# Final phase (projection of the summed messages, residual add, layer norm, store): split into four chunks of tiles and pipelined across the engines

A Trainium2 kernel in raw Bass, reviewed for correctness before it was run.

## The reference

~~~python
import numpy as np
import jax
import jax.numpy as jnp
def _softmax(x, axis=-1):
    return jax.nn.softmax(x, axis=axis)
def _gelu(x):
    return jax.nn.gelu(x, approximate=True)
def _silu(x):
    return jax.nn.silu(x)
def _sigmoid(x):
    return jax.nn.sigmoid(x)
def _layernorm(x, axis=-1, eps=1e-05):
    m = jnp.mean(x, axis=axis, keepdims=True)
    v = jnp.var(x, axis=axis, keepdims=True)
    return (x - m) / jnp.sqrt(v + eps)
def _scatter_add(tgt, idx, src, axis=0):
    return tgt.at[idx].add(src)
def _segment_sum(src, seg, n):
    return jax.ops.segment_sum(src, seg, n)
kernel_name = 'mk_gnn_resnorm_d1_gnn_r8_a45830'
def setup_inputs(seed: int=0):
    np.random.seed(seed)
    _w = jnp.asarray
    def _rec_inputs():
        import jax
        import jax.numpy as jnp
        _gk = jax.random.key(seed)
        x = -0.000202 + 1 * jax.random.normal(jax.random.fold_in(_gk, 1), (6250, 128), jnp.float32)
        src = jax.random.randint(jax.random.fold_in(_gk, 2), (200000,), 0, 6250, jnp.int32)
        dst = jax.random.randint(jax.random.fold_in(_gk, 3), (200000,), 0, 6250, jnp.int32)
        _o = jnp.argsort(dst, stable=True)
        src = src[_o]
        dst = dst[_o]
        edge_type_3 = jax.random.randint(jax.random.fold_in(_gk, 12), (200000,), 0, 3, jnp.int32)
        return (x, src, dst, edge_type_3)
    x, src, dst, edge_type_3 = _rec_inputs()
    def _L0_gnn_setup():
        import jax, jax.numpy as jnp
        import numpy as np
        N_NODES = 6250
        N_EDGES = 37500
        INPUT_DIM = 128
        HIDDEN_DIM = 256
        NUM_HEADS = 8
        HEAD_DIM = HIDDEN_DIM // NUM_HEADS
        NUM_EDGE_TYPES = 3
        key = jax.random.key(seed)
        ks = jax.random.split(key, 12)
        s_in = 1.0 / np.sqrt(INPUT_DIM)
        s_hid = 1.0 / np.sqrt(HIDDEN_DIM)
        return {'node_features': jax.random.normal(ks[0], (N_NODES, INPUT_DIM), jnp.float32), 'edges': jax.random.randint(ks[1], (N_EDGES, 2), 0, N_NODES), 'edge_types': jax.random.randint(ks[2], (N_EDGES,), 0, NUM_EDGE_TYPES), 'Wq': jax.random.normal(ks[3], (HIDDEN_DIM, INPUT_DIM), jnp.float32) * s_in, 'bq': jax.random.normal(ks[4], (HIDDEN_DIM,), jnp.float32) * s_in, 'Wk': jax.random.normal(ks[5], (HIDDEN_DIM, INPUT_DIM), jnp.float32) * s_in, 'bk': jax.random.normal(ks[6], (HIDDEN_DIM,), jnp.float32) * s_in, 'Wv': jax.random.normal(ks[7], (HIDDEN_DIM, INPUT_DIM), jnp.float32) * s_in, 'bv': jax.random.normal(ks[8], (HIDDEN_DIM,), jnp.float32) * s_in, 'edge_emb': jax.random.normal(ks[9], (NUM_EDGE_TYPES, HIDDEN_DIM), jnp.float32), 'Wo': jax.random.normal(ks[10], (INPUT_DIM, HIDDEN_DIM), jnp.float32) * s_hid, 'bo': jax.random.normal(ks[11], (INPUT_DIM,), jnp.float32) * s_hid}
    _L0_gnn_all = _L0_gnn_setup()
    _L0_gnn_in = {k: v for k, v in _L0_gnn_all.items() if k in ('Wq', 'bq', 'Wk', 'bk', 'Wv', 'bv', 'edge_emb', 'Wo', 'bo')}
    del _L0_gnn_all
    return {'x': x, 'src': src, 'dst': dst, 'edge_type_3': edge_type_3, 'L0_gnn_Wq': _L0_gnn_in['Wq'], 'L0_gnn_bq': _L0_gnn_in['bq'], 'L0_gnn_Wk': _L0_gnn_in['Wk'], 'L0_gnn_bk': _L0_gnn_in['bk'], 'L0_gnn_Wv': _L0_gnn_in['Wv'], 'L0_gnn_bv': _L0_gnn_in['bv'], 'L0_gnn_edge_emb': _L0_gnn_in['edge_emb'], 'L0_gnn_Wo': _L0_gnn_in['Wo'], 'L0_gnn_bo': _L0_gnn_in['bo']}
def reference(x, src, dst, edge_type_3, L0_gnn_Wq, L0_gnn_bq, L0_gnn_Wk, L0_gnn_bk, L0_gnn_Wv, L0_gnn_bv, L0_gnn_edge_emb, L0_gnn_Wo, L0_gnn_bo):
    import jax
    import jax.numpy as jnp
    def _L0_gnn_ref(node_features, edges, edge_types, Wq, bq, Wk, bk, Wv, bv, edge_emb, Wo, bo):
        import jax, jax.numpy as jnp
        import numpy as np
        N_NODES = 6250
        N_EDGES = 37500
        INPUT_DIM = 128
        HIDDEN_DIM = 256
        NUM_HEADS = 8
        HEAD_DIM = HIDDEN_DIM // NUM_HEADS
        NUM_EDGE_TYPES = 3
        Q = (node_features @ Wq.T + bq).reshape(-1, NUM_HEADS, HEAD_DIM)
        K = (node_features @ Wk.T + bk).reshape(-1, NUM_HEADS, HEAD_DIM)
        V = (node_features @ Wv.T + bv).reshape(-1, NUM_HEADS, HEAD_DIM)
        src = edges[:, 0]
        tgt = edges[:, 1]
        scale = 1.0 / jnp.sqrt(jnp.float32(HEAD_DIM))
        scores = jnp.einsum('ehd,egd->ehg', Q[src], K[tgt]) * scale
        attn = jax.nn.softmax(scores, axis=-1)
        msg = jnp.einsum('ehg,egd->ehd', attn, V[tgt]).reshape(-1, HIDDEN_DIM)
        msg = msg + edge_emb[edge_types]
        out_e = msg @ Wo.T + bo
        messages = jax.ops.segment_sum(out_e, src, num_segments=N_NODES)
        return messages
    edge_index_t = jnp.stack([src, dst], axis=1)
    x = _layernorm(x + _L0_gnn_ref(x, edge_index_t, edge_type_3, L0_gnn_Wq, L0_gnn_bq, L0_gnn_Wk, L0_gnn_bk, L0_gnn_Wv, L0_gnn_bv, L0_gnn_edge_emb, L0_gnn_Wo, L0_gnn_bo), axis=-1)
    return x
_drawn_inputs = setup_inputs
def setup_inputs(seed=0):
    import zlib
    import numpy as np
    out = dict(_drawn_inputs(seed))
    spreads = {}
    factors = {'L0_gnn_bq': 5.462, 'L0_gnn_bk': 5.102}
    for name, (base, spread) in spreads.items():
        noise = np.random.default_rng([zlib.crc32(name.encode()), seed]).standard_normal(out[name].shape)
        drawn = base * np.exp(spread * noise) if base else spread * noise
        out[name] = jnp.asarray(drawn.astype(out[name].dtype))
    for name, factor in factors.items():
        out[name] = (out[name] * factor).astype(out[name].dtype)
    return out
~~~

## The kernel before

This version passed the check below.

Parts that the change does not touch are left out, as marked.

~~~python
import numpy as np
import concourse.bass as bass
from concourse import mybir
from contextlib import ExitStack
FP32 = mybir.dt.float32
BF16 = mybir.dt.bfloat16
I32 = mybir.dt.int32
U32 = mybir.dt.uint32
ALU = mybir.AluOpType
ACT = mybir.ActivationFunctionType
AX = mybir.AxisListType
P = 128
N = 6250
E = 200000
D = 128
HD = 256
H = 8
DH = HD // H
KINDS = 3
NT = -(-N // P)
TAIL = N - (NT - 1) * P
EPS = 1e-5
SCALE = 1.0 / float(np.sqrt(np.float32(DH)))
GT = 16
GROUPS = 2 * (-(-E // (2 * GT * P)))
ET = GROUPS * GT
EFULL = E // P
HI = NT + 1
PADKEY = NT * P + P - 1
KCOLS = KINDS * NT
SLOTS = 8
BLOCKS = (E + (SLOTS - 1) * N) // SLOTS
NS = -(-BLOCKS // P)
TPS = SLOTS
SUP = P * SLOTS
BT = 4
RB = 8
BPT = 4
TROWS = N + P
def build(nc, x, src, dst, kind, wq, bq, wk, bk, wv, bv, emb, wo, bo, out):
    with ExitStack() as ctx:
        def sb(name, shape, dt=FP32, c=ctx):
            return c.enter_context(nc.sbuf_tensor(name, shape, dt))
        def sem(name):
            return ctx.enter_context(nc.semaphore(name))
        q_tab = nc.dram_tensor("q_tab", [NT * P, HD], FP32).ap()
        kv_tab = nc.dram_tensor("kv_tab", [NT * P, 2 * HD], FP32).ap()
        key_rows = nc.dram_tensor("key_rows", [ET, P], I32).ap()
        rec = nc.dram_tensor("rec", [NS * SUP, 2], I32).ap()
        sums = nc.dram_tensor("sums", [TROWS, HD], FP32).ap()
# ... lines 51 to 72 left out
        DCH = sem("DCH")
        pass_sp, pass_pool, pass_pe = sem("pass_sp"), sem("pass_pool"), sem("pass_pe")
        with ExitStack() as c1:
# ... lines 76 to 88 left out
            CH = -(-ET // P)
            REM = ET - (CH - 1) * P
            FR = EFULL - (CH - 1) * P
# ... lines 92 to 103 left out
            pt = c1.enter_context(nc.psum_tensor("pt", [P, 2, 512], FP32))
            pw = pt[:, :, :].rearrange("p a b -> p (a b)")
            px = c1.enter_context(nc.psum_tensor("px", [P, 512], FP32))
            pq = c1.enter_context(nc.psum_tensor("pq", [P, 2, 2, 512], FP32))
            hist = c1.enter_context(nc.psum_tensor("hist", [P, 512], FP32))
            HALF = 3 * HD // 2
            ACT_TILES = 7
# ... lines 111 to 124 left out
            def _(sp):
                for i, w in enumerate((wq, wk, wv)):
                    sp.dma_start(wl[:, 2 * i:2 * i + 2, :], w.rearrange("(c p) f -> p c f", p=P)).then_inc(weights_in, 16)
                sp.dma_start(wol[:, :], wo).then_inc(weights_in, 16)
                sp.dma_start(bob[:, :], bo.unsqueeze(0).to_broadcast([P, D])).then_inc(bias_in, 16)
                sp.wait_ge(pads1, 3)
                for r, a in zip(raw, (src, dst, kind)):
                    sp.dma_start(r[:, 0:CH - 1, :], a[0:(CH - 1) * P * P].rearrange("(c q e) -> q c e", q=P, e=P)).then_inc(edges_in, 16)
                    sp.dma_start(r[0:FR, CH - 1, :], a[(CH - 1) * P * P:EFULL * P].rearrange("(q e) -> q e", e=P)).then_inc(edges_in, 16)
                    sp.dma_start(r[FR:FR + 1, CH - 1, 0:E - EFULL * P], a[EFULL * P:E].unsqueeze(0)).then_inc(edges_in, 16)
                for i, b in enumerate((bq, bk, bv)):
                    sp.dma_start(bias[:, i * HD:(i + 1) * HD], b.unsqueeze(0).to_broadcast([P, HD])).then_inc(bias_in, 16)
                def load_x(t, par, rows):
                    sp.dma_start(xin[0:rows, par, :], x[bass.ds(t * P, rows), :]).then_inc(x_in[par], 16)
                def store_qkv(t, par):
                    sp.wait_ge(qkv_copied, t + 1)
                    sp.sem_inc(pass_sp, 1)
                    sp.dma_start(q_tab[bass.ds(t * P, P), :], qkv[:, par, 0:HD]).then_inc(qkv_out[par], 16)
                    sp.dma_start(kv_tab[bass.ds(t * P, P), :], qkv[:, par, HD:]).then_inc(qkv_out[par], 16)
                sp.wait_ge(pads_set, 1)
                load_x(0, 0, P)
# ... lines 146 to 148 left out
                sp.dma_start(key_rows[(CH - 1) * P:ET, :], raw[0][0:REM, CH - 1, :]).then_inc(rows_out, 16)
                def tile(t, par, rows=P):
                    sp.wait_ge(x_turned, t - 1)
                    sp.sem_inc(pass_sp, 1)
# ... lines 153 to 184 left out
            def _(act):
# ... lines 186 to 190 left out
                act.dma_start(sums[0:nfull * P, :].rearrange("(t p) d -> p t d", p=P),
                              zero[:, :].unsqueeze(1).to_broadcast([P, nfull, HD])).then_inc(inits_out, 16)
                act.dma_start(sums[nfull * P:TROWS, :], zero[0:TROWS - nfull * P, :]).then_inc(inits_out, 16)
                def copy_qkv(t, par):
                    act.wait_ge(qkv_done, t + 1)
                    if not isinstance(t, int) or t >= 2:
                        act.wait_ge(qkv_out[par], 32 * (t // 2) if isinstance(t, int) else 16 * (t - par))
                    act.activation(qkv[:, par, :].rearrange("p (c n) -> p c n", c=2), pq[:, par, :, 0:HALF], ACT.Copy)\
                       .then_inc(qkv_copied, 1)
                def onehot(g, par):
# ... lines 201 to 209 left out
                    match(ACT_TILES - 1).then_inc(act_onehots, 1)
                def tile(t, par):
                    for j in range(2):
                        onehot(2 * t + j, j)
                    act.wait_ge(x_turned, t + 1)
                    if not isinstance(t, int) or t >= 2:
                        act.wait_ge(qkv_done, t - 1)
                    act.activation(xt[:, par, :], px[:, 0:P], ACT.Copy).then_inc(xt_copied, 1)
                    if not isinstance(t, int) or t >= 2:
                        copy_qkv(t - 2, par)
# ... lines 220 to 229 left out
            def _(pe):
# ... lines 231 to 239 left out
                pe.wait_ge(wo_copied, 1)
                pe.wait_ge(emb_in, 16 * KINDS)
                for k in range(KINDS):
                    for c in range(2):
# ... lines 244 to 258 left out
                def count(g, par):
# ... lines 260 to 264 left out
                    last.then_inc(counted, 1)
                def project(t, par):
                    pe.wait_ge(xt_copied, t + 1)
                    if not isinstance(t, int) or t >= 2:
# ... lines 269 to 273 left out
                    last.then_inc(qkv_done, 1)
                def tile(t, par):
                    pe.wait_ge(x_in[par], 16 * (t // 2 + 1) if isinstance(t, int) else 8 * (t - par) + 16)
                    if not isinstance(t, int) or t >= 1:
                        pe.wait_ge(xt_copied, t)
# ... lines 279 to 290 left out
                pe.wait_ge(row_tot, 1)
                pe.matmul(pt[:, 0, 0:1], above[:, :], scan[:, NT - 1:NT], start=True, stop=True).then_inc(prefixed, 1)
            @block.vector
            def _(dve):
                chain = [0]
                def link(ins):
                    chain[0] += 1
                    ins.then_inc(DCH, 1)
                    dve.wait_ge(DCH, chain[0])
                for r, pad in zip(raw, (PADKEY, PADKEY, KINDS)):
                    dve.memset(r[:, CH - 1, :], pad).then_inc(pads1, 1)
# ... lines 302 to 351 left out
                dve.sem_clear(DCH)
                def onehot(g, par, first):
                    if not first:
                        dve.wait_ge(counted, g - 1)
                    dve.tensor_copy(win[:, par, 0, :], lo_c[:, bass.ds(g * GT, GT)]).then_inc(windows, 1)
                    dve.tensor_copy(win[:, par, 1, :], cid_c[:, bass.ds(g * GT, GT)]).then_inc(DCH, 1)
                    dve.wait_ge(DCH, par + 1)
                    for k in range(GT):
                        if k >= ACT_TILES:
# ... lines 361 to 386 left out
        with ExitStack() as c2:
# ... lines 388 to 405 left out
            free_slot = c2.enter_context(nc.psum_tensor("free_slot", [P, 512], FP32))
            look = c2.enter_context(nc.psum_tensor("look", [P, 4, 512], FP32))
# ... lines 408 to 414 left out
            def _(sp):
                def load(g, par, first):
                    if not first:
                        sp.wait_ge(krow_read, g - 1)
                        sp.sem_inc(pass_sp, 1)
                    sp.dma_start(krow[:, par, :], key_rows[bass.ds(g * GT, GT), :].rearrange("t e -> (t e)")
                                 .unsqueeze(0).to_broadcast([P, GT * P])).then_inc(krow_in[par], 16)
                load(0, 0, True)
                load(1, 1, True)
# ... lines 424 to 427 left out
            def _(gp):
                def scatter(g, par):
                    gp.wait_ge(placed, g + 1)
                    gp.sem_inc(pass_pool, 1)
                    for k in range(GT):
                        gp.indirect_dma_start(out=rec, out_offset=bass.IndirectOffsetOnAxis(ap=place[:, par, k:k + 1].bitcast(U32), axis=0),
                                              in_=recs[:, par, k, :], in_offset=None, bounds_check=NS * SUP - 1,
                                              oob_is_err=False).then_inc(scattered[par], 16)
                with gp.Fori(0, GROUPS // 2) as i:
                    for par in range(2):
# ... lines 438 to 441 left out
            def _(act):
                def snap(t, k, first):
                    act.wait_ge(tallied, t + 1)
                    if not first:
                        act.wait_ge(looked, t - 1)
                    act.activation(taken[:, k % 2, :], free_slot[:, 0:HI], ACT.Copy).then_inc(snapped, 1)
                def distance(g, t, par, k):
                    if k == 0:
                        act.wait_ge(lows, g + 1)
                    act.activation(far[:, k % 4, :], lrow[:, par, k * P:(k + 1) * P], ACT.Square,
                                   bias=neg_part[:, 0:1]).then_inc(distant, 1)
                def match(t, par, k, first):
                    act.wait_ge(distant, t + 1)
                    if not first:
                        act.wait_ge(looked, t - 2 * GT + 1)
                    act.activation(oh_t[:, par, k, :], far[:, k % 4, :], ACT.Relu, scale=-1.0, bias=1.0).then_inc(turned_t, 1)
                def tile(g, t, k, par, first, snaps, last):
                    if snaps:
                        snap(t - GT, k, first)
# ... lines 461 to 477 left out
            def _(pe):
                pe.matmul(free_slot[:, 0:HI], ident[:, :], first_slot[:, :], start=True, stop=False,
                          skip_group_check=True).then_inc(tallied, 1)
                def tile(g, t, par, k, first):
                    if k == 0:
                        pe.wait_ge(ohs, g + 1)
                    pe.wait_ge(snapped, t + 1)
                    pe.matmul(free_slot[:, 0:HI], oh_e[:, par, k, :], oh_h[:, par, k, :], start=False, stop=False,
                              skip_group_check=True).then_inc(tallied, 1)
                    if not first:
                        pe.wait_ge(selected, t - 3)
                    pe.wait_ge(turned_t, t + 1)
                    pe.matmul(look[:, k % 4, 0:HI], oh_t[:, par, k, :], taken[:, k % 2, :], start=True,
                              stop=True).then_inc(looked, 1)
                for k in range(2 * GT):
                    tile(k // GT, k, k // GT, k % GT, k < 4)
# ... lines 494 to 497 left out
            def _(dve):
                chain = [0]
                def link(ins):
                    chain[0] += 1
                    ins.then_inc(DCH, 1)
                    dve.wait_ge(DCH, chain[0])
                def step(g, par, do_oh, do_sel, gs=None, early=False):
                    q = 1 - par
                    if do_oh:
                        for n, a in enumerate((key_c, dst_c, lo_c, hi_c)):
                            last = dve.tensor_copy(win2[:, par, n, :], a[:, bass.ds(g * GT, GT)])
                        link(last)
                        dve.wait_ge(krow_in[par], 16 * (g // 2 + 1) if isinstance(g, int) else 8 * (g - par) + 16)
                        if not isinstance(g, int) or g >= 2:
                            dve.wait_ge(distant, (g - 1) * GT)
                        dve.tensor_scalar(lrow[:, par, :], krow[:, par, :], P - 1, None, ALU.bitwise_and).then_inc(lows, 1)
                    for k in range(GT):
                        if do_oh:
# ... lines 516 to 529 left out
                    if do_sel:
                        dve.wait_ge(selected, gs * GT + GT)
                        link(dve.tensor_tensor(sl[:, :], base[:, q, :], within[:, q, :], ALU.add))
                        if not early:
                            dve.wait_ge(scattered[q], (GT * 16) * (gs // 2) if isinstance(gs, int) else (GT * 8) * (gs - q))
                        link(dve.tensor_copy(sli[:, 0, :], sl[:, :]))
                        link(dve.tensor_scalar(sli[:, 1, :], sli[:, 0, :], 31, 3, ALU.bitwise_and, ALU.logical_shift_left))
# ... lines 537 to 554 left out
        with ExitStack() as c3:
# ... lines 556 to 586 left out
            ps = c3.enter_context(nc.psum_tensor("ps", [P, 2, BT * HD], FP32))
            po = c3.enter_context(nc.psum_tensor("po", [P, 2, 512], FP32))
            pt = c3.enter_context(nc.psum_tensor("pgat", [P, 512], FP32))
            pmix = c3.enter_context(nc.psum_tensor("pmix", [P, 512], FP32))
# ... lines 591 to 601 left out
            ADD_LAG = 6
            block = c3.enter_context(nc.Block())
            PEEL = 8
            LOOPS = (PEEL // 4, (NS - 2) // 4)
            TAIL_S = LOOPS[1] * 4
            def has(s, lag):
                return not isinstance(s, int) or 0 <= s - lag < NS
            def uses(s, k, ring, n):
                return n * (s // ring + 1) if isinstance(s, int) else n // ring * (s - k) + n
            @block.sync
            def _(sp):
                def load(s, k):
# ... lines 614 to 618 left out
                    sp.dma_start(slot_rec[:, k, :, :].rearrange("p j f -> p (j f)"),
                                 rec[bass.ds(s * SUP, SUP), :].rearrange("(p j) f -> p (j f)", p=P)).then_inc(rec_in[k], 16)
                    view = rec[bass.ds(s * SUP, SUP), 1].rearrange("(q b o j) -> q b o j", q=4, b=BPT, o=SLOTS)[:, :, 0, :]
                    with nc.allow_non_contiguous_dma(reason="one source a block"):
                        for q in range(4):
                            sp.dma_start(blk_src[32 * q:32 * q + 32, k, :],
                                         view[q].rearrange("b j -> j b").unsqueeze(2)).then_inc(rec_in[k], 16)
                for s in range(PEEL):
                    load(s, s % 4)
# ... lines 628 to 633 left out
            def _(gp):
                def body(s, k):
                    par = k % 2
                    if has(s, 0):
# ... lines 638 to 642 left out
                        gp.indirect_dma_start(out=qg[:, par, :], out_offset=None, in_=q_tab,
                                              in_offset=bass.IndirectOffsetOnAxis(ap=blk_src[:, k, :].bitcast(U32), axis=0),
                                              bounds_check=N - 1, oob_is_err=False).then_inc(q_in[par], 16)
                        for b in range(2):
                            r = 2 * k + b
# ... lines 648 to 650 left out
                            for i in range(BT):
                                gp.indirect_dma_start(out=kv[:, r, i, :], out_offset=None, in_=kv_tab,
                                                      in_offset=bass.IndirectOffsetOnAxis(
                                                          ap=slot_rec[:, k, BT * b + i, 0:1].bitcast(U32), axis=0),
                                                      bounds_check=N - 1, oob_is_err=False).then_inc(kv_in[r], 16)
                    if has(s, ADD_LAG):
                        d = s - ADD_LAG
# ... lines 658 to 662 left out
                        gp.indirect_dma_start(out=sums, out_offset=bass.IndirectOffsetOnAxis(
                                                  ap=row_i[:, (k - ADD_LAG) % 4, :].bitcast(U32), axis=0),
                                              in_=summed[:, (k - ADD_LAG) % 2, :], in_offset=None, bounds_check=TROWS - 1,
                                              oob_is_err=True, compute_op=ALU.add).then_inc(added, 16)
                gp.wait_ge(kv_clear, 1)
                gp.sem_inc(pass_pool, 1)
# ... lines 669 to 741 left out
            def _(pe):
# ... lines 743 to 777 left out
                def body(s, k):
# ... lines 779 to 787 left out
                    if has(s, 4):
                        pe.matmul(psum_b, same[:, k, :], mt[:, par, :], start=True, stop=True).then_inc(blocks_summed, 1)
                    if has(s, 1):
                        pe.wait_ge(src_floated, s)
                        pe.matmul(prow, src_f[:, 1 - par, :].to_broadcast([P, P]), perm[:, :], start=True, stop=True)
                        pe.matmul(pcol, perm[:, :], src_f[:, 1 - par, :], start=True, stop=True).then_inc(src_rowed, 1)
                    if has(s, 1):
                        gather(2 * s - 1, 1)
# ... lines 796 to 811 left out
            def _(dve):
                chain = [0]
                def tick(ins):
                    chain[0] += 1
                    ins.then_inc(DCH, 1)
                    return chain[0]
                def link(ins):
                    dve.wait_ge(DCH, tick(ins))
                dve.memset(qg[:, :, :], 0.0)
                dve.memset(kv[:, 0:4, :, :].rearrange("p a b c -> p (a b c)"), 0.0).then_inc(kv_clear, 1)
                dve.memset(qd[:, :, :, :, :].rearrange("p a j q c -> p (a j q c)"), 0.0)
                dve.tensor_scalar(group_i[:, 0:1], part_i[:, :], 2, None, ALU.logical_shift_right)
                link(dve.tensor_scalar(group_i[:, 1:2], part_i[:, :], BPT - 1, None, ALU.bitwise_and))
                link(dve.tensor_copy(group_f[:, :], group_i[:, :]))
                dve.tensor_scalar(take[:, :], iota_row[:, 0:BPT], group_f[:, 1:2], None, ALU.is_equal)
                link(dve.memset(gather_h[:, :, :].rearrange("p i c -> p (i c)"), 0.0))
                for i in range(BT):
                    last = dve.tensor_scalar(gather_h[:, i, :].rearrange("p (q i h) -> p q i h", q=4, i=BT)[:, :, i, :],
                                             iota_row[:, 0:4 * H].rearrange("p (q h) -> p q h", q=4), group_f[:, 0:1], None, ALU.is_equal)
                link(last)
                dve.tensor_copy(take_s[:, :, :], take[:, :].unsqueeze(2).to_broadcast([P, BPT, SLOTS]))
                dve.memset(ad[:, :, :, :, :].rearrange("p a j q c -> p (a j q c)"), 0.0).then_inc(kv_clear, 1)
                dve.sem_clear(DCH)
                chain[0] = 0
                def turn_k(s, k, b):
                    r = 2 * k + b
                    n = 2 * s + b
                    dve.wait_ge(kv_in[r], uses(s, k, 4, 64))
                    if not isinstance(n, int) or n >= 2:
                        dve.wait_ge(scored, n - 1)
                    dve.transpose(kt[:, b, :].rearrange("p (i c) -> p i c", i=BT), kv[:, r, :, 0:HD]).then_inc(k_turned, 1)
# ... lines 843 to 848 left out
                def period(s, k, b):
                    par = k % 2
                    n = 2 * s + b
                    now = has(s, 0)
                    old = has(s, 1) if b == 0 else has(s, 0)
                    new = has(s, 0) if b == 0 else has(s, -1)
                    w_par = par if b == 1 else 1 - par
                    ahead = (k + 1) % 4
                    def attention(i):
                        return dve.tensor_tensor(at[:, 1 - b, i, :, :].rearrange("p g (h b) -> p g h b", h=H),
                                                 ex[:, 1 - b, :, H * i:H * i + H].unsqueeze(3).to_broadcast([P, H, H, BPT]),
                                                 rm[:, i, :, :].unsqueeze(1).to_broadcast([P, H, H, BPT]), ALU.mult)
                    if b == 1 and has(s, -2):
                        turn_q(s + 2, par)
# ... lines 863 to 865 left out
                    if new:
                        dve.wait_ge(scored, n + 2)
                        to, at_ps = (a[:, 1 - b, 2 * HD:].rearrange("p (m c) -> p m c", c=BPT * SLOTS) for a in (own_sc, ps))
                        dve.tensor_tensor(to, at_ps, take_s[:, :, :].rearrange("p b o -> p (b o)").unsqueeze(1)
                                          .to_broadcast([P, 2 * H, BPT * SLOTS]), ALU.mult).then_inc(picked_dve, 1)
                    if now:
                        dve.wait_ge(t_turned, n + 1)
                        most = tick(dve.tensor_reduce(mx[:, :], se[:, b, :, :].rearrange("p g c -> p c g"), AX.X, ALU.max))
                    if old:
                        dve.wait_ge(exped, n)
                        summed_up = tick(dve.tensor_reduce(den[:, :], ex[:, 1 - b, :, :].rearrange("p g c -> p c g"), AX.X, ALU.add))
                    if now:
                        dve.wait_ge(DCH, most)
                        dve.tensor_tensor(se[:, b, :, :], se[:, b, :, :], mx[:, :].unsqueeze(1).to_broadcast([P, H, BT * H]),
                                          ALU.subtract).then_inc(shifted, 1)
                    if old:
                        dve.wait_ge(DCH, summed_up)
                        inverted = tick(dve.reciprocal(den[:, :], den[:, :]))
                    if b == 0 and has(s, -1):
                        if has(s, 1):
                            dve.wait_ge(src_rowed, s)
                        dve.tensor_copy(src_f[:, 1 - par, :], blk_src[:, ahead, :]).then_inc(src_floated, 1)
                        valid_set = tick(dve.tensor_scalar(valid[:, :], slot_rec[:, ahead, :, 0], float(N), None, ALU.is_lt))
                    if b == 1 and now:
                        dve.wait_ge(src_rowed, s + 1)
                        if has(s, 4):
                            dve.wait_ge(blocks_summed, s - 3)
                        column = tick(dve.tensor_copy(src_b[:, :], pcol))
                    if old:
                        dve.wait_ge(DCH, inverted)
                        weights = tick(dve.tensor_tensor(rm[:, :, :, :],
                                                         den[:, :].rearrange("p (i h) -> p i h", h=H).unsqueeze(3).to_broadcast([P, BT, H, BPT]),
                                                         mask[:, w_par, BT * (1 - b):BT * (1 - b) + BT, :].unsqueeze(2)
                                                         .to_broadcast([P, BT, H, BPT]), ALU.mult))
                    if b == 0 and has(s, -1):
                        turn_k(s + 1, ahead, 1)
                    if b == 1 and has(s, -2):
                        turn_k(s + 2, (k + 2) % 4, 0)
                    if b == 1 and now:
                        dve.wait_ge(DCH, column)
                        dve.tensor_scalar(same[:, k, :], prow, src_b[:, :], None, ALU.is_equal)
                        dve.tensor_scalar(keep[:, 1:2], src_b[:, :], float(N), None, ALU.is_lt)
                        dve.tensor_tensor(row_f[:, :], src_b[:, :], trash[:, :], ALU.subtract)
                        earlier = tick(dve.scalar_tensor_tensor(junk3[:, :], prow, src_b[:, :], below[:, :], ALU.is_equal,
                                                                ALU.mult, accum_out=early_n[:, :]))
                    if old:
                        dve.wait_ge(DCH, weights)
                        if not isinstance(n, int) or n >= 3:
                            dve.wait_ge(spread, 2 * n - 4)
                        attention(0)
                    if b == 0 and has(s, -1):
                        dve.wait_ge(DCH, valid_set)
                        tick(dve.tensor_tensor(mask[:, 1 - par, :, :], valid[:, :].unsqueeze(2).to_broadcast([P, TPS, BPT]),
                                               own[:, :].unsqueeze(1).to_broadcast([P, TPS, BPT]), ALU.mult))
                    if b == 1 and now:
                        dve.wait_ge(DCH, earlier)
                        kept = tick(dve.scalar_tensor_tensor(keep[:, 0:1], early_n[:, :], 0.0, keep[:, 1:2], ALU.is_equal, ALU.mult))
                    if old:
                        attention(1).then_inc(weighed, 1)
                    if b == 1 and now:
                        dve.wait_ge(DCH, kept)
                        row = tick(dve.scalar_tensor_tensor(row_f[:, :], row_f[:, :], keep[:, 0:1], trash[:, :], ALU.mult, ALU.add))
                    if old:
                        attention(2)
                        attention(3).then_inc(weighed, 1)
                    if b == 1 and now:
                        dve.wait_ge(DCH, row)
                        if has(s, 4):
                            dve.wait_ge(added, 16 * (s - 3))
                        dve.tensor_copy(row_i[:, k, :], row_f[:, :]).then_inc(same_built, 1)
                    if b == 0 and has(s, 2):
                        dve.wait_ge(valued, 2 * s - 2)
                        if has(s, 4):
                            dve.wait_ge(blocks_summed, s - 3)
                        dve.transpose(mt[:, par, :], po[:, par, 0:HD].rearrange("p (r h b) -> p h r b", r=TPS, h=H))\
                           .then_inc(m_turned, 1)
                    if b == 1 and has(s, 3):
                        dve.wait_ge(blocks_summed, s - 2)
                        if has(s, 5):
                            dve.wait_ge(added, 16 * (s - 4))
                        dve.tensor_copy(summed[:, 1 - par, :], psum_b).then_inc(summed_copied, 1)
                def body(s, k):
                    period(s, k, 0)
                    period(s, k, 1)
                    if chain[0]:
                        dve.wait_ge(DCH, chain[0])
                        dve.sem_clear(DCH)
                        chain[0] = 0
                for s in range(-2, PEEL):
                    body(s, s % 4)
                with dve.Fori(*LOOPS) as i:
                    for k in range(4):
                        body(4 * i + k, k)
                for s in range(TAIL_S, NS + 3):
                    body(s, s % 4)
        with ExitStack() as c4:
            RING = 4
            xs = sb("xs", [P, NT, D], FP32, c4)
            sq = kv[:, :, :, :].rearrange("p a b c -> p (a b c)")[:, 0:NT * D].rearrange("p (t d) -> p t d", d=D)
            ms = sb("ms", [P, RING, HD], FP32, c4)
            mst = sb("mst", [P, 2, HD], FP32, c4)
            stat = sb("stat", [P, 3, NT], FP32, c4)
            pt4 = c4.enter_context(nc.psum_tensor("pt4", [P, 2, 512], FP32))
            py4 = c4.enter_context(nc.psum_tensor("py4", [P, 2, 512], FP32))
            x_all, steps, squared, rooted, y_out = sem("x_all"), sem("steps"), sem("squared"), sem("rooted"), sem("y_out")
            centred, cleared, varied = sem("centred"), sem("cleared"), sem("varied")
            ms_in = [sem(f"ms_in{i}") for i in range(RING)]
            ms_turned, mst_copied, out_done, x_added = sem("ms_turned"), sem("mst_copied"), sem("out_done"), sem("x_added")
            block = c4.enter_context(nc.Block())
            @block.sync
            def _(sp):
                def load(t, r):
                    sp.dma_start(ms[:, r, :], sums[bass.ds(t * P, P), :]).then_inc(ms_in[r], 16)
                for r in range(RING):
                    load(r, r)
                sp.wait_ge(cleared, 1)
                sp.dma_start(xs[:, 0:NT - 1, :], x[0:(NT - 1) * P, :].rearrange("(t p) d -> p t d", p=P)).then_inc(x_all, 16)
                sp.dma_start(xs[0:TAIL, NT - 1, :], x[(NT - 1) * P:N, :]).then_inc(x_all, 16)
                with sp.Fori(1, NT // RING) as i:
                    for r in range(RING):
                        sp.wait_ge(ms_turned, RING * i + r - 3)
                        sp.sem_inc(pass_sp, 1)
                        load(RING * i + r, r)
                sp.wait_ge(ms_turned, NT - RING)
                load(NT - 1, 0)
                sp.wait_ge(steps, 1)
                sp.dma_start(out[0:(NT - 1) * P, :].rearrange("(t p) d -> p t d", p=P), xs[:, 0:NT - 1, :]).then_inc(y_out, 16)
                sp.dma_start(out[(NT - 1) * P:N, :], xs[0:TAIL, NT - 1, :]).then_inc(y_out, 16)
                sp.wait_ge(y_out, 32)
            @block.tensor
            def _(pe):
                def tile(t, r, uses_r, first):
                    k = r % 2
                    pe.wait_ge(ms_in[r], 16 * uses_r)
                    for c in range(2):
                        last = pe.transpose(pt4[:, k, c * P:(c + 1) * P], ms[:, r, c * P:(c + 1) * P], ident[:, :])
                    last.then_inc(ms_turned, 1)
                    pe.wait_ge(mst_copied, t + 1)
                    if not first:
                        pe.wait_ge(x_added, t - 1)
                    for c in range(2):
                        last = pe.matmul(py4[:, k, 0:D], mst[:, k, c * P:(c + 1) * P], wot[:, c, :], start=(c == 0), stop=(c == 1))
                    last.then_inc(out_done, 1)
                for r in range(RING):
                    tile(r, r, 1, r < 2)
                with pe.Fori(1, NT // RING) as i:
                    for r in range(RING):
                        tile(RING * i + r, r, i + 1, False)
                tile(NT - 1, 0, NT // RING + 1, False)
            @block.scalar
            def _(act):
                def tile(t, k, first):
                    act.wait_ge(ms_turned, t + 1)
                    if not first:
                        act.wait_ge(out_done, t - 1)
                    act.activation(mst[:, k, :], pt4[:, k, 0:HD], ACT.Copy).then_inc(mst_copied, 1)
                tile(0, 0, True)
                tile(1, 1, True)
                with act.Fori(1, NT // 2) as i:
                    for k in range(2):
                        tile(2 * i + k, k, False)
                tile(NT - 1, 0, False)
                act.wait_ge(centred, 1)
                act.activation(sq, xs[:, :, :], ACT.Square).then_inc(squared, 1)
                act.wait_ge(varied, 1)
                act.activation(stat[:, 1, :], stat[:, 0, :], ACT.Sqrt).then_inc(rooted, 1)
            @block.vector
            def _(dve):
                chain = [0]
                def link(ins):
                    chain[0] += 1
                    ins.then_inc(DCH, 1)
                    dve.wait_ge(DCH, chain[0])
                def per_row(a):
                    return a.unsqueeze(2).to_broadcast([P, NT, D])
                dve.memset(xs[:, NT - 1, :], 0.0).then_inc(cleared, 1)
                dve.wait_ge(x_all, 32)
                for k in range(KINDS):
                    for t in range(NT):
                        last = dve.scalar_tensor_tensor(xs[:, t, :], kindw[:, k, :], counts[:, k, t:t + 1], xs[:, t, :], ALU.mult, ALU.add)
                    link(last)
                def add(t, k):
                    dve.wait_ge(out_done, t + 1)
                    dve.tensor_tensor(xs[:, bass.ds(t, 1), :].rearrange("p a d -> p (a d)"), py4[:, k, 0:D],
                                      xs[:, bass.ds(t, 1), :].rearrange("p a d -> p (a d)"), ALU.add).then_inc(x_added, 1)
                with dve.Fori(0, NT // 2) as i:
                    for k in range(2):
                        add(2 * i + k, k)
                add(NT - 1, 0)
                dve.wait_ge(x_added, NT)
                link(dve.tensor_reduce(stat[:, 2, :], xs[:, :, :], AX.X, ALU.add))
                link(dve.tensor_scalar(stat[:, 2, :], stat[:, 2, :], 1.0 / D, None, ALU.mult))
                dve.tensor_tensor(xs[:, :, :], xs[:, :, :], per_row(stat[:, 2, :]), ALU.subtract).then_inc(centred, 1)
                dve.wait_ge(squared, 1)
                link(dve.tensor_reduce(stat[:, 2, :], sq, AX.X, ALU.add))
                dve.tensor_scalar(stat[:, 0, :], stat[:, 2, :], 1.0 / D, EPS, ALU.mult, ALU.add).then_inc(varied, 1)
                dve.wait_ge(rooted, 1)
                link(dve.reciprocal(stat[:, 2, :], stat[:, 1, :]))
                dve.tensor_tensor(xs[:, :, :], xs[:, :, :], per_row(stat[:, 2, :]), ALU.mult).then_inc(steps, 1)
_INS = ["x", "src", "dst", "edge_type_3", "L0_gnn_Wq", "L0_gnn_bq", "L0_gnn_Wk", "L0_gnn_bk", "L0_gnn_Wv", "L0_gnn_bv",
        "L0_gnn_edge_emb", "L0_gnn_Wo", "L0_gnn_bo"]
def kernel(**inputs):
    import numpy as _np
    import concourse.bacc as _bacc
    from concourse import mybir as _mybir
    from concourse.bass_utils import run_bass_kernel_spmd as _run
    nc = _bacc.Bacc("TRN2", target_bir_lowering=False, num_devices=1)
    arrays, args = {}, []
    for name in _INS:
        a = _np.ascontiguousarray(inputs[name])
        arrays[f"in_{name}_dram"] = a
        args.append(nc.dram_tensor(f"in_{name}_dram", a.shape, _mybir.dt.from_np(a.dtype), kind="ExternalInput").ap())
    args.append(nc.dram_tensor("out_0_dram", (N, D), _mybir.dt.float32, kind="ExternalOutput").ap())
    build(nc, *args)
    r = _run(nc, [arrays], core_ids=[0])
    return r.results[0]["out_0_dram"]
~~~

## The change

The last phase used to load all of x, add every projected tile, and only then normalise and store the whole array. The change splits the 49 tiles into four chunks, each with its own load semaphore, and runs the mean, square, variance, root and scaling of a finished chunk while later tiles are still being projected. The tensor engine transposes tile t+1 before it projects tile t, so the scalar engine's PSUM copy is hidden. The vector engine staggers the three edge-kind additions over neighbouring tiles, so that it rarely waits on its own previous result.

~~~diff
--- before.py
+++ after.py
@@ -966,103 +966,130 @@
             mst = sb("mst", [P, 2, HD], FP32, c4)
             stat = sb("stat", [P, 3, NT], FP32, c4)
             pt4 = c4.enter_context(nc.psum_tensor("pt4", [P, 2, 512], FP32))
             py4 = c4.enter_context(nc.psum_tensor("py4", [P, 2, 512], FP32))
-            x_all, steps, squared, rooted, y_out = sem("x_all"), sem("steps"), sem("squared"), sem("rooted"), sem("y_out")
+            steps, squared, rooted, y_out = sem("steps"), sem("squared"), sem("rooted"), sem("y_out")
             centred, cleared, varied = sem("centred"), sem("cleared"), sem("varied")
             ms_in = [sem(f"ms_in{i}") for i in range(RING)]
             ms_turned, mst_copied, out_done, x_added = sem("ms_turned"), sem("mst_copied"), sem("out_done"), sem("x_added")
+            CHUNKS = 4
+            edge = [c * NT // CHUNKS for c in range(CHUNKS + 1)]
+            xs_in = [sem(f"xs_in{c}") for c in range(CHUNKS)]
             block = c4.enter_context(nc.Block())
+            def after(t, lag):
+                return [c for c in range(CHUNKS) if min(edge[c + 1] + lag, NT - 1) == t]
             @block.sync
             def _(sp):
                 def load(t, r):
                     sp.dma_start(ms[:, r, :], sums[bass.ds(t * P, P), :]).then_inc(ms_in[r], 16)
+                def rows(a, c, hi):
+                    return a[edge[c] * P:hi * P, :].rearrange("(t p) d -> p t d", p=P)
                 for r in range(RING):
                     load(r, r)
+                for c in range(CHUNKS):
+                    hi = min(edge[c + 1], NT - 1)
+                    sp.dma_start(xs[:, edge[c]:hi, :], rows(x, c, hi)).then_inc(xs_in[c], 16)
                 sp.wait_ge(cleared, 1)
-                sp.dma_start(xs[:, 0:NT - 1, :], x[0:(NT - 1) * P, :].rearrange("(t p) d -> p t d", p=P)).then_inc(x_all, 16)
-                sp.dma_start(xs[0:TAIL, NT - 1, :], x[(NT - 1) * P:N, :]).then_inc(x_all, 16)
+                sp.dma_start(xs[0:TAIL, NT - 1, :], x[(NT - 1) * P:N, :]).then_inc(xs_in[CHUNKS - 1], 16)
                 with sp.Fori(1, NT // RING) as i:
                     for r in range(RING):
                         sp.wait_ge(ms_turned, RING * i + r - 3)
                         sp.sem_inc(pass_sp, 1)
                         load(RING * i + r, r)
                 sp.wait_ge(ms_turned, NT - RING)
                 load(NT - 1, 0)
-                sp.wait_ge(steps, 1)
-                sp.dma_start(out[0:(NT - 1) * P, :].rearrange("(t p) d -> p t d", p=P), xs[:, 0:NT - 1, :]).then_inc(y_out, 16)
+                for c in range(CHUNKS):
+                    hi = min(edge[c + 1], NT - 1)
+                    sp.wait_ge(steps, c + 1)
+                    sp.dma_start(rows(out, c, hi), xs[:, edge[c]:hi, :]).then_inc(y_out, 16)
                 sp.dma_start(out[(NT - 1) * P:N, :], xs[0:TAIL, NT - 1, :]).then_inc(y_out, 16)
-                sp.wait_ge(y_out, 32)
+                sp.wait_ge(y_out, 16 * (CHUNKS + 1))
             @block.tensor
             def _(pe):
-                def tile(t, r, uses_r, first):
+                def turn(t, r, uses_r, first):
                     k = r % 2
                     pe.wait_ge(ms_in[r], 16 * uses_r)
+                    if not first:
+                        pe.wait_ge(mst_copied, t - 1)
                     for c in range(2):
                         last = pe.transpose(pt4[:, k, c * P:(c + 1) * P], ms[:, r, c * P:(c + 1) * P], ident[:, :])
                     last.then_inc(ms_turned, 1)
+                def project(t, k, first):
                     pe.wait_ge(mst_copied, t + 1)
                     if not first:
                         pe.wait_ge(x_added, t - 1)
                     for c in range(2):
                         last = pe.matmul(py4[:, k, 0:D], mst[:, k, c * P:(c + 1) * P], wot[:, c, :], start=(c == 0), stop=(c == 1))
                     last.then_inc(out_done, 1)
-                for r in range(RING):
-                    tile(r, r, 1, r < 2)
+                turn(0, 0, 1, True)
+                for t in range(RING):
+                    turn(t + 1, (t + 1) % RING, (t + 1) // RING + 1, t < 1)
+                    project(t, t % 2, t < 2)
                 with pe.Fori(1, NT // RING) as i:
                     for r in range(RING):
-                        tile(RING * i + r, r, i + 1, False)
-                tile(NT - 1, 0, NT // RING + 1, False)
+                        turn(RING * i + r + 1, (r + 1) % RING, i + 1 + (r + 1) // RING, False)
+                        project(RING * i + r, r % 2, False)
+                project(NT - 1, 0, False)
             @block.scalar
             def _(act):
-                def tile(t, k, first):
+                for t in range(NT):
                     act.wait_ge(ms_turned, t + 1)
-                    if not first:
+                    if t >= 2:
                         act.wait_ge(out_done, t - 1)
-                    act.activation(mst[:, k, :], pt4[:, k, 0:HD], ACT.Copy).then_inc(mst_copied, 1)
-                tile(0, 0, True)
-                tile(1, 1, True)
-                with act.Fori(1, NT // 2) as i:
-                    for k in range(2):
-                        tile(2 * i + k, k, False)
-                tile(NT - 1, 0, False)
-                act.wait_ge(centred, 1)
-                act.activation(sq, xs[:, :, :], ACT.Square).then_inc(squared, 1)
-                act.wait_ge(varied, 1)
-                act.activation(stat[:, 1, :], stat[:, 0, :], ACT.Sqrt).then_inc(rooted, 1)
+                    act.activation(mst[:, t % 2, :], pt4[:, t % 2, 0:HD], ACT.Copy).then_inc(mst_copied, 1)
+                    for c in range(CHUNKS):
+                        tiles = slice(edge[c], edge[c + 1])
+                        if c in after(t, 4):
+                            act.wait_ge(centred, c + 1)
+                            act.activation(sq[:, tiles, :], xs[:, tiles, :], ACT.Square).then_inc(squared, 1)
+                        if c in after(t, 8):
+                            act.wait_ge(varied, c + 1)
+                            act.activation(stat[:, 1, tiles], stat[:, 0, tiles], ACT.Sqrt).then_inc(rooted, 1)
             @block.vector
             def _(dve):
                 chain = [0]
-                def link(ins):
+                def tick(ins):
                     chain[0] += 1
                     ins.then_inc(DCH, 1)
-                    dve.wait_ge(DCH, chain[0])
-                def per_row(a):
-                    return a.unsqueeze(2).to_broadcast([P, NT, D])
+                    return chain[0]
+                def link(ins):
+                    dve.wait_ge(DCH, tick(ins))
+                def per_row(c):
+                    return stat[:, 2, edge[c]:edge[c + 1]].unsqueeze(2).to_broadcast([P, edge[c + 1] - edge[c], D])
                 dve.memset(xs[:, NT - 1, :], 0.0).then_inc(cleared, 1)
-                dve.wait_ge(x_all, 32)
-                for k in range(KINDS):
-                    for t in range(NT):
-                        last = dve.scalar_tensor_tensor(xs[:, t, :], kindw[:, k, :], counts[:, k, t:t + 1], xs[:, t, :], ALU.mult, ALU.add)
-                    link(last)
-                def add(t, k):
+                kind_added = {}
+                for u in range(NT + KINDS):
+                    for k in range(KINDS):
+                        t = u - k
+                        if 0 <= t < NT:
+                            if k:
+                                dve.wait_ge(DCH, kind_added[t])
+                            elif t in edge:
+                                c = edge.index(t)
+                                dve.wait_ge(xs_in[c], 32 if c == CHUNKS - 1 else 16)
+                            kind_added[t] = tick(dve.scalar_tensor_tensor(xs[:, t, :], kindw[:, k, :], counts[:, k, t:t + 1],
+                                                                          xs[:, t, :], ALU.mult, ALU.add))
+                    t = u - KINDS
+                    if t < 0:
+                        continue
+                    dve.wait_ge(DCH, kind_added[t])
                     dve.wait_ge(out_done, t + 1)
-                    dve.tensor_tensor(xs[:, bass.ds(t, 1), :].rearrange("p a d -> p (a d)"), py4[:, k, 0:D],
-                                      xs[:, bass.ds(t, 1), :].rearrange("p a d -> p (a d)"), ALU.add).then_inc(x_added, 1)
-                with dve.Fori(0, NT // 2) as i:
-                    for k in range(2):
-                        add(2 * i + k, k)
-                add(NT - 1, 0)
-                dve.wait_ge(x_added, NT)
-                link(dve.tensor_reduce(stat[:, 2, :], xs[:, :, :], AX.X, ALU.add))
-                link(dve.tensor_scalar(stat[:, 2, :], stat[:, 2, :], 1.0 / D, None, ALU.mult))
-                dve.tensor_tensor(xs[:, :, :], xs[:, :, :], per_row(stat[:, 2, :]), ALU.subtract).then_inc(centred, 1)
-                dve.wait_ge(squared, 1)
-                link(dve.tensor_reduce(stat[:, 2, :], sq, AX.X, ALU.add))
-                dve.tensor_scalar(stat[:, 0, :], stat[:, 2, :], 1.0 / D, EPS, ALU.mult, ALU.add).then_inc(varied, 1)
-                dve.wait_ge(rooted, 1)
-                link(dve.reciprocal(stat[:, 2, :], stat[:, 1, :]))
-                dve.tensor_tensor(xs[:, :, :], xs[:, :, :], per_row(stat[:, 2, :]), ALU.mult).then_inc(steps, 1)
+                    dve.tensor_tensor(xs[:, t, :], py4[:, t % 2, 0:D], xs[:, t, :], ALU.add).then_inc(x_added, 1)
+                    for c in range(CHUNKS):
+                        tiles = slice(edge[c], edge[c + 1])
+                        if t == edge[c + 1] - 1:
+                            dve.wait_ge(x_added, t + 1)
+                            link(dve.tensor_reduce(stat[:, 2, tiles], xs[:, tiles, :], AX.X, ALU.add))
+                            link(dve.tensor_scalar(stat[:, 2, tiles], stat[:, 2, tiles], 1.0 / D, None, ALU.mult))
+                            dve.tensor_tensor(xs[:, tiles, :], xs[:, tiles, :], per_row(c), ALU.subtract).then_inc(centred, 1)
+                        if c in after(t, 6):
+                            dve.wait_ge(squared, c + 1)
+                            link(dve.tensor_reduce(stat[:, 2, tiles], sq[:, tiles, :], AX.X, ALU.add))
+                            dve.tensor_scalar(stat[:, 0, tiles], stat[:, 2, tiles], 1.0 / D, EPS, ALU.mult, ALU.add).then_inc(varied, 1)
+                        if c in after(t, 9):
+                            dve.wait_ge(rooted, c + 1)
+                            link(dve.reciprocal(stat[:, 2, tiles], stat[:, 1, tiles]))
+                            dve.tensor_tensor(xs[:, tiles, :], xs[:, tiles, :], per_row(c), ALU.mult).then_inc(steps, 1)
 _INS = ["x", "src", "dst", "edge_type_3", "L0_gnn_Wq", "L0_gnn_bq", "L0_gnn_Wk", "L0_gnn_bk", "L0_gnn_Wv", "L0_gnn_bv",
         "L0_gnn_edge_emb", "L0_gnn_Wo", "L0_gnn_bo"]
 def kernel(**inputs):
     import numpy as _np
~~~

## The check

The check is the build for the chip, then a run in the instruction-level simulator with its race detector on. The run must end, and the outputs must be finite and agree with the reference within bounds. The ways it can end:

A. it passes
B. a data race: two accesses to the same memory (SBUF, PSUM or DRAM) that nothing orders, a PSUM bank conflict among them
C. a semaphore race: a wait that different increments can meet, or an increment or clear that is not ordered with a wait and can change what the wait sees
D. deadlock or hang: instructions wait on each other for ever, whether the build finds the cycle, the simulator stops, or the run times out
E. NaN or inf turns up in an output or on the way
F. wrong values: finite, but they differ from the reference by more than the check allows
G. a read of memory that was never written or still holds another tile's data, or an access out of bounds
H. the build refuses the kernel: no space, an operand or instruction that the hardware rules do not allow, or a check of the builder such as low-precision accumulation
I. the chip stops the program with an error

## The review, before the run

Numbers first. NT = 49, `edge` = [0, 12, 24, 36, 49], TAIL = 106. `after` gives lag 4 → t = 16, 28, 40, 48; lag 6 → 18, 30, 42, 48; lag 8 → 20, 32, 44, 48; lag 9 → 21, 33, 45, 48. Each chunk appears once per lag and in order, so `centred`, `squared`, `varied`, `rooted` and `steps` each count 1 to 4 in chunk order.

**Deadlock between ACT, DVE and PE (the place that deserves the least trust).**
- ACT at t = 16 waits `centred` 1, which DVE gives at t = 11. That needs `project(11)`, hence `mst_copied` 12; ACT has already given 17.
- DVE at t = 18 waits `squared` 1, from ACT at 16. ACT at 20 waits `varied` 1, from DVE at 18, which needs `mst_copied` 19 against 21 given.
- DVE at t = 21 waits `rooted` 1, from ACT at 20. Before that DVE needs `out_done` 22, so ACT has already passed tile 20.
- The middle chunks repeat this 12 and 24 tiles later.
- At t = 48 ACT copies first, then waits `centred` 4, squares, waits `varied` 4 and takes the root. DVE at 48 runs centre, wait `squared`, variance, wait `rooted`, scale. The two orders match, so there is no cycle.

**pt4.** `turn(t)` overwrites the bank of tile t-2 after `pe.wait_ge(mst_copied, t - 1)`, which means copy t-2 has finished. Only tiles 0 and 1 skip it. The two halves are separate 2 KiB banks, so PE and ACT do not share one.

**mst and py4.** The ACT copy of tile t waits `out_done` ≥ t-1, so `project(t-2)` has finished reading. `project(t)` waits `x_added` ≥ t-1, so add t-2 has read its bank. The tensor engine finishes `project(t-1)` before it reaches `turn(t+1)`, so the lookahead needs nothing that stands later in its own stream.

**ms ring.** The prologue turns tiles 0 to 4 and the loop i = 1..11 turns 5 to 48. `i + 1 + (r + 1) // RING` equals t//4 + 1 for the turned tile. Tile 4 waits `ms_in[0]` ≥ 32, and its load waits only `ms_turned` ≥ 1. Projects cover 0..3, 4..47 and 48.

**x loads.** Chunks cover tiles 0–11, 12–23, 24–35 and 36–47, none touching the memset tile 48. The tail DMA still waits `cleared`. Chunk 3 has two DMAs on `xs_in[3]` and DVE waits for the full 32. Issuing the chunk loads before `cleared` relies on the boundary between blocks, as the `ms` loads already did.

**Kind additions.** At step u, k = 1 and k = 2 wait the tick their tile got at u-1, and the final add waits the k = 2 tick. `tick` on DCH is the pattern already used in the edge phase. DCH is cleared at the end of every body there that ticks it, so it starts at 0; it ends at 147 + 16 = 163.

**stat and xs.** The mean reduce waits `x_added` t+1. Both small steps are linked. The variance reduce's write of `stat[:, 2, tiles]` follows `squared`, which follows `centred`, so the subtract is done with it. The reciprocal follows `varied` and `rooted`. The final multiply overwrites `xs` only after Square has read it. Chunks are disjoint.

**sq on kv.** Square now runs while `ms` and `mst` are live. Both versions use the same view and the same c4 buffers in the same order. With ordinary in-order allocation, an overlap reaching `ms` or `mst` would also cover `xs` or `stat`, and the earlier version would have been wrong.

**Stores.** The chunk ranges plus the tail cover all 6250 rows. Five DMAs give 80, and the wait is `16 * (CHUNKS + 1)`. `steps` is waited per chunk.

**Numerics and shapes.** Each tile keeps the same arithmetic order, and rows normalise independently. Rows 106–127 of the last tile still come from the memset. Three more semaphores are used, unlikely to exhaust the 256 on the core, of which some are reserved. Copy, Square and Sqrt now interleave, which may cost table loads but leaves values unchanged.

Chances: A 91%, B 3%, C 1.5%, D 2%, E 0.3%, F 0.7%, G 0.5%, H 0.9%, I 0.1%.

Forecast: A.

## The result

The version passed the check.

## Which parts matter

Each of these was run through the same check:

- the change without its part at lines 970 to 970 (from `x_all, steps, squared, rooted, y_out = sem("x_all"), sem("steps"), sem`) of the kernel before: passed the check

## Why

The phase holds because each hand-over between engines has a count that names the right predecessor, and the chunk waits can be met in both directions.

**Chunk waits between ACT and DVE.** `edge` is [0, 12, 24, 36, 49]. ACT squares at tiles 16, 28, 40, 48 and takes the root at 20, 32, 44, 48. DVE centres at 11, 23, 35, 48, waits `squared` at 18, 30, 42, 48 and waits `rooted` at 21, 33, 45, 48. Two limits on the tiles, together with the same order of centre, square, variance, root and scale in both streams, keep this free of a cycle.
- *ACT waiting at tile s for DVE at tile t.* DVE needs `out_done` t+1, hence copy t. ACT makes copy s before its chunk waits, so as far as the copies go t ≤ s is enough: 11 ≤ 16, 18 ≤ 20, 48 ≤ 48.
- *DVE waiting at t for ACT at s.* Copy s needs `project(s-2)`, which needs the adds up to s-4. DVE has done the adds up to t, so as far as copy s goes s ≤ t+4 is enough: 16 against 18, 20 against 21, 48 against 48.

Two slips would break it (neither run). With the chunk loop placed before the copy in ACT's tile 48, ACT would wait for `centred` 4. DVE's add 48 stands before that increment and needs copy 48, which would then stand after ACT's wait. With DVE's `squared` wait for chunk 0 at tile 11, `project(14)` would lack `x_added` 13, so ACT would never make copy 16, behind which the first Square stands.

**pt4.** `turn(t)` reuses the bank of tile t-2 after `pe.wait_ge(mst_copied, t - 1)`. That wait repeats one already met: in PE's order `project(t-2)` comes before `turn(t)` and waits for the same count. Asking for t+1 instead would hang (not run), since copy t needs the `ms_turned` that `turn(t)` itself gives.

**mst and py4.** Copy t waits `out_done` t-1, so `project(t-2)` has read that half. `project(t)` waits `x_added` t-1, so add t-2 has read its bank.

**ms ring.** Slot 0 receives tiles 0, 4, ..., 48, thirteen loads. `turn(48)` comes at i = 11, r = 3 and waits `16 * uses_r` with uses 11 + 1 + 1 = 13. Without `(r + 1) // RING`, the turn that wraps to slot 0 could read the previous occupant.

**Loads of x.** Chunk 3 has two DMAs on `xs_in[3]`, and DVE waits 32. A wait for 16 could be met before both had landed. The tail DMA still follows `cleared`, so the memset of tile 48 comes before it.

**Staggered additions.** Every read of a tile's previous sum waits `kind_added[t]`, and the mean waits `x_added` t+1. The order of additions per tile is unchanged: kinds 0, 1, 2, then the projection.

**stat and xs reuse.** The variance reduce overwrites `stat[:, 2, tiles]` after `squared`, which follows `centred`, which the subtract itself raises. The final multiply overwrites `xs` after Square has read it.

**What the evidence does not settle.** The run with line 970 left unchanged differs only in keeping `x_all` declared and unused. It passed, so dropping that semaphore is neutral; it says nothing about the pipeline. No run removes a wait or moves a lag, so which waits are needed rests on counting. Where `kv` lies relative to `ms` and `mst`, now live while `sq` is written, is in lines left out; the pass gives no sign of an overlap. Speed was not shown.

## On a chip

The pass does not show timing or behaviour on a chip. The Trainium skill's page "VectorE: DVE Perf Modes" warns that dense completion increments from one engine can deadlock another on trn2, and this version raises 147 `DCH` ticks in the kind additions alone; nothing shown says whether that rate matters. Any activation table reloads that the interleaved Copy, Square and Sqrt cause would cost time.

## The review in hindsight

The forecast was right. The deciding step was to turn `after` into tile numbers and walk the ACT and DVE waits in both directions, including tile 48, where ACT's Copy stands before its waits and the slack is zero. The counts for the `ms` ring, the two DMAs on `xs_in[3]` and `y_out` also hold.

Two points were looser than they read. The pt4 paragraph reaches a correct conclusion but credits `pe.wait_ge(mst_copied, t - 1)` with the protection, although `project(t-2)`, earlier in the same stream, already waits for that count. The review quoted the first wait, used the second as "hence `mst_copied` 12", and did not compare them. The `sq` paragraph reasons from "ordinary in-order allocation", which the printed lines do not establish; the run supports the conclusion, not that premise.

## What to carry to other kernels

When a serial phase is cut into chunks that run beside each other, write out the tile number of every cross-engine wait and check both directions: the holder must be able to reach its increment without anything further from the waiter. Check the last chunk separately, because clamped lags put several steps on one tile and the order inside that tile then decides. When one semaphore counts two DMAs in flight together, wait for the full sum, since the Trainium skill's page "DMA: Bandwidth & Descriptors" says that intermediate counts do not tell which bytes have landed.
